# A change to a kernel

A Trainium2 kernel in Tile for eight cores. Each change is traced through the code before it is run; then its result is given, and at the end why.

## The inputs

From the reference program:

~~~python
kernel_name = 'mk_prb_d1_jaxref_r8_455eb1'
~~~

The reference program's inputs, by name, type and shape, before any split over the cores:

~~~text
L0_attn_hidden_states: bfloat16 [1, 1024, 512]
L0_attn_in_proj_w: bfloat16 [18560, 512]
L0_attn_conv_w: bfloat16 [10240, 1, 4]
L0_attn_conv_b: bfloat16 [10240]
L0_attn_dt_bias: bfloat16 [128]
L0_attn_A_log: bfloat16 [128]
L0_attn_D: bfloat16 [128]
L0_attn_norm_w: bfloat16 [8192]
L0_attn_out_proj_w: bfloat16 [512, 8192]
L0_ffn_c1_w: bfloat16 [16, 512]
L0_ffn_c2_w: bfloat16 [1792, 16]
L0_ffn_w1: bfloat16 [1792, 512]
L0_ffn_w2t: bfloat16 [1792, 512]
~~~

## The kernel

This version passes the check below.

~~~python
import concourse.bass as bass
import concourse.tile as tile
from concourse import mybir
from concourse.kernels.custom_comms.mesh import (
    tile_mesh_allgather_device,
    tile_mesh_reducescatter_device,
)
ALL8 = ("core_a", "core_b", "hbm")
BF = mybir.dt.bfloat16
F32 = mybir.dt.float32
ACT = mybir.ActivationFunctionType
ALU = mybir.AluOpType
AX = mybir.AxisListType
P = 128
HID = 512
T = 1024
NC_ = T // P
KK = HID // P
H = 16
HD = 64
DIN = 8192
GRP = 1024
INT = 224
PIECES = (2, 2, 2, 2)
LOOK = 2
GLOOK = 2
def input_shard_spec():
    return {
        "L0_attn_dt_bias": (ALL8,),
        "L0_attn_A_log": (ALL8,),
        "L0_attn_D": (ALL8,),
        "L0_attn_norm_w": (ALL8,),
        "L0_attn_out_proj_w": (None, ALL8),
        "L0_ffn_c2_w": (ALL8, None),
        "L0_ffn_w1": (ALL8, None),
        "L0_ffn_w2t": (ALL8, None),
    }
def kernel(tc, ins, outs):
    nc = tc.nc
    x_d = ins["L0_attn_hidden_states"]
    w_d = ins["L0_attn_in_proj_w"]
    cw_d = ins["L0_attn_conv_w"]
    cb_d = ins["L0_attn_conv_b"]
    out = outs[0]
    pid = nc.sync.partition_id()
    with (
        tc.sbuf_pool(name="const", bufs=1) as cst,
        tc.sbuf_pool(name="raw", bufs=1) as rawp,
        tc.sbuf_pool(name="work", bufs=2) as wk,
        tc.psum_pool(name="ps", bufs=2) as ps,
    ):
        def psA(shape, name, dt=F32):
            return ps.tile(shape, dt, name=name, tag="A", bufs=3)
        def psY(shape, name):
            return ps.tile(shape, F32, name=name, tag="Y", bufs=3)
        def psT(shape, name, dt=BF):
            return ps.tile(shape, dt, name=name, tag="T", bufs=2)
        def r2(shape, name):
            return rawp.tile(shape, BF, name=name, tag="r2", bufs=8)
        ET = mybir.EngineType
        with tc.manual_schedule(engines={ET.SP, ET.Activation}):
            nc.scalar.preload_act_table_set("natural_log_exp_and_others")
            xin = []
            def load_x(g, eng):
                t_ = wk.tile([P, 2, HID], BF, name="xin", tag="xin", bufs=4)
                eng.dma_start(out=t_[:], in_=x_d[0, g * 2 * P:(g + 1) * 2 * P, :].rearrange("(c p) k -> p c k", p=P))
                xin.append(t_)
            load_x(0, nc.scalar)
            load_x(1, nc.scalar)
            wdc = rawp.tile([32, HID], BF, name="wdc")
            wb = r2([P, 2, HID], "wb")
            wxT = cst.tile([P, KK, GRP], BF, name="wxT")
            for k in range(KK):
                nc.sync.dma_start_transpose(out=wxT[:, k, :], in_=w_d[bass.ds(pid * GRP + DIN, GRP), k * P:(k + 1) * P])
            load_x(2, nc.sync)
            load_x(3, nc.sync)
            for i in range(2):
                nc.sync.dma_start(out=wb[:, i, :], in_=w_d[bass.ds(pid * P + (2 * DIN + 1024 * i), P), :])
            nc.sync.dma_start(out=wdc[0:16, :], in_=w_d[bass.ds(pid * H + (2 * DIN + 2048), H), :])
            nc.sync.dma_start(out=wdc[16:32, :], in_=ins["L0_ffn_c1_w"][:, :])
            cwx = cst.tile([P, 8, 4], BF, name="cwx")
            cwb = cst.tile([P, 2, 4], BF, name="cwb")
            cbb = cst.tile([P, 2], BF, name="cbb")
            cbx = cst.tile([P, 8], BF, name="cbx")
            wgT = cst.tile([P, KK, GRP], BF, name="wgT")
            wbT = cst.tile([P, KK, 2, P], BF, name="wbT")
            nc.sync.dma_start(
                out=cwx[:],
                in_=cw_d[bass.ds(pid * GRP, GRP), 0, :].rearrange("(p q) k -> p q k", q=8),
            )
            nc.sync.dma_start(out=cbx[:], in_=cb_d[bass.ds(pid * GRP, GRP)].rearrange("(p q) -> p q", q=8))
            for i in range(2):
                nc.sync.dma_start(out=cwb[:, i, :], in_=cw_d[bass.ds(pid * P + (DIN + 1024 * i), P), 0, :])
                nc.sync.dma_start(out=cbb[:, i:i + 1], in_=cb_d[bass.ds(pid * P + (DIN + 1024 * i), P)].unsqueeze(1))
            for i in range(2):
                nc.sync.dma_start_transpose(out=wbT[:, :, i, :], in_=wb[:, i, :])
            c2 = rawp.tile([112, 2, 2, 16], BF, name="c2")
            for i in range(2):
                nc.sync.dma_start(out=c2[:, :, i, :], in_=ins["L0_ffn_c2_w"].rearrange("(q p) k -> p q k", q=2))
        w1T = cst.tile([P, KK, INT], BF, name="w1T")
        w2 = cst.tile([112, 2, HID], BF, name="w2")
        wo = [r2([P, GRP], "wo") for _ in range(4)]
        xres = cst.tile([P, NC_, HID // 8], BF, name="xres")
        nw = cst.tile([P, 8], BF, name="nw")
        def late_loads():
            for k in range(KK):
                nc.sync.dma_start_transpose(out=wgT[:, k, :], in_=w_d[bass.ds(pid * GRP, GRP), k * P:(k + 1) * P])
            for k in range(KK):
                nc.sync.dma_start_transpose(out=w1T[:, k, :], in_=ins["L0_ffn_w1"][:, k * P:(k + 1) * P])
            nc.sync.dma_start(out=w2[:], in_=ins["L0_ffn_w2t"].rearrange("(q p) k -> p q k", q=2))
            for mb in range(4):
                nc.sync.dma_start(out=wo[mb][:], in_=ins["L0_attn_out_proj_w"][mb * P:(mb + 1) * P, :])
            nc.sync.dma_start(out=xres[:], in_=x_d[0, :, bass.ds(pid * (HID // 8), HID // 8)].rearrange("(c p) k -> p c k", p=P))
            nc.sync.dma_start(out=nw[:], in_=ins["L0_attn_norm_w"].rearrange("(p q) -> p q", q=8))
        with tc.manual_schedule(engines={ET.Pool, ET.DVE}):
            onesf = cst.tile([P, P], F32, name="onesf")
            nc.vector.memset(onesf[:], 1.0)
            onesb = cst.tile([P, P], BF, name="onesb")
            nc.vector.memset(onesb[:], 1.0)
            def tri(name, cmp, base, pat, mult, src, dt_):
                f = cst.tile([P, P], dt_, name=name)
                nc.gpsimd.affine_select(out=f[:], in_=src[:], compare_op=cmp, fill=0.0,
                                        base=base, pattern=[[pat, P]], channel_multiplier=mult)
                return f
            ident = tri("identb", ALU.is_equal, 0, -1, 1, onesb, BF)
            alog = cst.tile([P, H], BF, name="alog")
            dtb = cst.tile([P, H], BF, name="dtb")
            dD = cst.tile([P, H], BF, name="dD")
            for t_, nm in ((dtb, "L0_attn_dt_bias"), (alog, "L0_attn_A_log"), (dD, "L0_attn_D")):
                nc.gpsimd.dma_start(out=t_[:], in_=ins[nm][:].unsqueeze(0).broadcast_to([P, H]))
            le_f = tri("lef", ALU.is_ge, 0, 1, -1, onesf, F32)
            le_b = tri("leb", ALU.is_ge, 0, 1, -1, onesb, BF)
            gt_f = tri("gtf", ALU.is_gt, 0, -1, 1, onesf, F32)
            gt_b = tri("gtb", ALU.is_gt, 0, -1, 1, onesb, BF)
            mhalf = cst.tile([P, 2], F32, name="mhalf")
            nc.gpsimd.memset(mhalf[:, 0:1], -0.5)
            nc.gpsimd.memset(mhalf[:, 1:2], 0.5)
            eps = cst.tile([P, 1], F32, name="eps")
            nc.vector.memset(eps[:], 1e-5)
            leE = cst.tile([P, P, H], BF, name="leE")
            nc.gpsimd.tensor_copy(out=leE[:], in_=le_b[:].unsqueeze(2).broadcast_to([P, P, H]))
        def cp(eng, out, in_):
            if eng is nc.scalar:
                nc.scalar.copy(out=out, in_=in_)
            else:
                eng.tensor_copy(out=out, in_=in_)
        def transpose_group(srcs, dst, width=P, eng=None, rows=P, psum=None):
            n = len(srcs)
            pt = (psum or psT)([P, n, width], "ptr", BF)
            for i, s in enumerate(srcs):
                nc.tensor.transpose(pt[0:rows, i, :], s, ident[0:s.shape[0], 0:s.shape[0]])
            cp(eng or nc.vector, dst, pt[0:rows])
        xnT = cst.tile([P, NC_, KK, P], BF, name="xnT")
        mvs = cst.tile([P, 2, 4, 2], F32, name="mvs")
        rss = cst.tile([P, 2, 4], F32, name="rss")
        nmean = cst.tile([P, 3], F32, name="nmean")
        def ln_stats(c):
            st = wk.tile([P, 6], F32, name="st")
            nc.vector.bn_stats(out=st[:], in_=xin[c // 2][:, c % 2, :])
            nc.vector.bn_aggr(out=mvs[:, c // 4, c % 4, :], in_=st[:])
        def ln_stats_act(c):
            x_ = xin[c // 2][:, c % 2, :]
            junk = wk.tile([P, GRP], BF, name="sq", bufs=1)
            nc.scalar.activation(out=junk[:, 0:HID], in_=x_, func=ACT.Copy, accum_out=nmean[:, 0:1])
            nc.scalar.activation(out=nmean[:, 1:2], in_=nmean[:, 0:1], func=ACT.Copy, scale=-1.0 / HID)
            nc.scalar.activation(out=junk[:, HID:GRP], in_=x_, func=ACT.Square, bias=nmean[:, 1:2],
                                 accum_out=nmean[:, 2:3])
            r = rss[:, c // 4, c % 4:c % 4 + 1]
            nc.scalar.activation(out=r, in_=nmean[:, 2:3], func=ACT.Ln, scale=1.0 / HID, bias=eps[:])
            nc.scalar.activation(out=r, in_=r, func=ACT.Exp, scale=-0.5)
        def ln_rstd(c, n=2):
            r = rss[:, c // 4, c % 4:c % 4 + n]
            nc.scalar.activation(out=r, in_=mvs[:, c // 4, c % 4:c % 4 + n, 1], func=ACT.Ln, bias=eps[:])
            nc.scalar.activation(out=r, in_=r, func=ACT.Exp, scale=-0.5)
        def ln_apply(c, mean=None):
            xn = xin[c // 2][:, c % 2, :]
            nc.vector.tensor_scalar(out=xn, in0=xn, scalar1=mvs[:, c // 4, c % 4, 0:1] if mean is None else mean,
                                    scalar2=rss[:, c // 4, c % 4:c % 4 + 1],
                                    op0=ALU.subtract if mean is None else ALU.add, op1=ALU.mult)
        def ln_trans(c, eng=nc.scalar, psum=None):
            xn = xin[c // 2][:, c % 2, :]
            transpose_group([xn[:, k * P:(k + 1) * P] for k in range(KK)],
                            xnT[:, c], eng=eng, psum=psum)
        def ln_trans_dma(g):
            nc.sync.dma_start_transpose(out=xnT[:, 2 * g:2 * g + 2].rearrange("p c k t -> p (c k) t"),
                                        in_=xin[g][:].rearrange("p c k -> p (c k)"))
        wdcT = cst.tile([P, KK, 32], BF, name="wdcT")
        PAD = 3
        bpre = cst.tile([P, 2, PAD + T], BF, name="bpre")
        nc.vector.memset(bpre[:, :, 0:PAD], 0.0)
        xpre = cst.tile([P, 2, 8 * (PAD + 512)], BF, name="xpre")
        def xp(q, th, a=0, b=PAD + 512):
            return xpre[:, th, q * (PAD + 512) + a:q * (PAD + 512) + b]
        nc.vector.memset(xpre[:, 0, :].rearrange("p (q t) -> p q t", q=8)[:, :, 0:PAD], 0.0)
        cwxf = cst.tile([P, 8, 4], F32, name="cwxf")
        cwbf = cst.tile([P, 2, 4], F32, name="cwbf")
        cbxf = cst.tile([P, 8], F32, name="cbxf")
        dgb = cst.tile([P, 2, 4, P], BF, name="dgb")
        BCT = cst.tile([P, 2, T], BF, name="BCT")
        Btok = cst.tile([P, NC_, P], BF, name="Btok")
        nc.vector.memset(dgb[:, 0], 0.0)
        def warm(n):
            wt = psY([P, 512], "warm")
            for _ in range(n):
                nc.tensor.matmul(wt[:], onesb[:], dgb[:, 0].rearrange("p k f -> p (k f)"), start=True, stop=True)
        def proj1(dst, lhs, th, eng):
            pp = psA([P, 512], "pp")
            for k in range(KK):
                nc.tensor.matmul(pp[:].rearrange("p (c t) -> p c t", c=4), lhs(k), xnT[:, th * 4:(th + 1) * 4, k, :],
                                 start=(k == 0), stop=(k == KK - 1))
            cp(eng, dst, pp[:])
        def proj_bc(i, th, eng):
            t0 = th * 512
            proj1(bpre[:, i, PAD + t0:PAD + t0 + 512], lambda k: wbT[:, k, i, :], th, eng)
        def proj_x(q, th, eng):
            proj1(xp(q, th, PAD), lambda k: wxT[:, k, :].rearrange("p (c q) -> p q c", q=8)[:, q, :], th, eng)
        z = cst.tile([P, NC_, H], F32, name="z")
        za = cst.tile([P, NC_, H], F32, name="za")
        dt = cst.tile([P, NC_, H], F32, name="dt")
        Ab = cst.tile([P, H], F32, name="Ab")
        a = cst.tile([P, NC_, H], F32, name="a")
        abf = cst.tile([P, NC_, H], BF, name="abf")
        edec = cst.tile([P, 3, NC_, H], F32, name="edec")
        uhl = cst.tile([P, NC_, 2, 16], BF, name="uhl")
        dtx = cst.tile([P, NC_, H, 8], BF, name="dtx")
        ex = cst.tile([P, NC_, H, 8], BF, name="ex")
        wx_ = cst.tile([P, NC_, H, 8], BF, name="wx_")
        sx = cst.tile([P, NC_, H, 8], BF, name="sx")
        dDx = cst.tile([P, H, 8], BF, name="dDx")
        zps = []
        def dt_proj():
            zp = psA([P, NC_, 32], "zp")
            zps.append(zp)
            for c in range(NC_):
                for k in range(KK):
                    nc.tensor.matmul(zp[:, c, :], xnT[:, c, k, :], wdcT[:, k, :],
                                     start=(k == 0), stop=(k == KK - 1))
        def dt_chain1():
            zp = zps[0]
            nc.vector.tensor_tensor(out=z[:], in0=zp[:, :, 0:16], in1=dtb[:].unsqueeze(1).broadcast_to([P, NC_, H]),
                                    op=ALU.add)
            nc.vector.scalar_tensor_tensor(out=za[:], in0=z[:], scalar=-1.0, in1=z[:], op0=ALU.mult, op1=ALU.min)
            nc.scalar.activation(out=Ab[:], in_=alog[:], func=ACT.Exp)
            nc.scalar.activation(out=za[:], in_=za[:], func=ACT.Exp)
            nc.scalar.activation(out=za[:], in_=za[:], func=ACT.Ln, bias=1.0)
            nc.vector.tensor_copy(out=uhl[:, :, 0, :], in_=zp[:, :, 16:32])
            nc.vector.tensor_tensor(out=uhl[:, :, 1, :], in0=zp[:, :, 16:32], in1=uhl[:, :, 0, :], op=ALU.subtract)
        def dt_chain2():
            nc.vector.scalar_tensor_tensor(out=dt[:], in0=z[:], scalar=0.0, in1=za[:], op0=ALU.max, op1=ALU.add)
            nc.vector.scalar_tensor_tensor(out=a[:], in0=dt[:], scalar=-1.0,
                                           in1=Ab[:].unsqueeze(1).broadcast_to([P, NC_, H]),
                                           op0=ALU.mult, op1=ALU.mult)
            nc.vector.tensor_copy(out=abf[:], in_=a[:])
        def decays():
            cums = psA([P, 3, NC_ * H], "cums")
            af = a[:].rearrange("p c h -> p (c h)")
            nc.tensor.matmul(cums[:, 0, :], le_f[:], af, start=True, stop=True)
            nc.tensor.matmul(cums[:, 1, :], gt_f[:], af, start=True, stop=True)
            nc.tensor.matmul(cums[:, 2, :], onesf[:], af, start=True, stop=True)
            nc.scalar.activation(out=edec[:].rearrange("p s c h -> p s (c h)"), in_=cums[:], func=ACT.Exp)
        def expand_dve():
            nc.vector.tensor_tensor(out=edec[:, 1], in0=edec[:, 1], in1=dt[:], op=ALU.mult)
        def expand():
            for t_, src in ((dtx, dt[:]), (ex, edec[:, 0]), (wx_, edec[:, 1]), (sx, edec[:, 2])):
                nc.gpsimd.tensor_copy(out=t_[:], in_=src.unsqueeze(3).broadcast_to([P, NC_, H, 8]))
            nc.gpsimd.tensor_copy(out=dDx[:], in_=dD[:].unsqueeze(2).broadcast_to([P, H, 8]))
        L = cst.tile([P, NC_, H, P], BF, name="L")
        Rs = {}
        def makeR(c, eng=nc.vector, n=1):
            R = wk.tile([P, P, H], BF, name="R", tag="r4", bufs=3)
            w = P // n
            for i in range(n):
                eng.tensor_tensor(out=R[:, i * w:(i + 1) * w], in0=leE[:, i * w:(i + 1) * w],
                                  in1=abf[:, c, :].unsqueeze(1).broadcast_to([P, w, H]), op=ALU.mult)
            Rs[c] = R
        def makeL(c, b):
            df = psY([P, 32, H], "df")
            nc.tensor.matmul(df[:].rearrange("p i h -> p (i h)"), gt_b[:],
                             Rs[c][:, b * 32:(b + 1) * 32, :].rearrange("p i h -> p (i h)"), start=True, stop=True)
            nc.scalar.activation(out=L[:, c, :, b * 32:(b + 1) * 32].rearrange("p h i -> p i h"),
                                 in_=df[:], func=ACT.Exp)
        def conv_consts(i):
            for t_, src in (((cwxf, cwx), (cbxf, cbx)), ((cwbf, cwb),))[i]:
                nc.vector.tensor_copy(out=t_[:], in_=src[:])
        def conv_diag_bc():
            for i in range(2):
                nc.gpsimd.tensor_tensor(out=dgb[:, i], in0=ident[:].unsqueeze(1).broadcast_to([P, 4, P]),
                                        in1=cwbf[:, i, :].unsqueeze(2).broadcast_to([P, 4, P]), op=ALU.mult)
        bcs = {}
        def conv_bc_pe(th, psum, parts=range(2)):
            t0 = th * 512
            for i in parts:
                pp = psum([P, 512], "pp")
                for k in range(4):
                    nc.tensor.matmul(pp[:], dgb[:, i, k, :], bpre[:, i, t0 + k:t0 + k + 512],
                                     start=(k == 0), stop=(k == 3))
                bcs[th, i] = pp
        def conv_bc_act(th):
            t0 = th * 512
            for i in range(2):
                nc.scalar.activation(out=BCT[:, i, t0:t0 + 512], in_=bcs[th, i][:], func=ACT.Silu, bias=cbb[:, i:i + 1])
        def b_trans(th):
            nc.sync.dma_start_transpose(out=Btok[:, th * 4:(th + 1) * 4, :], in_=BCT[:, 0, th * 512:(th + 1) * 512])
        def conv_x(q, th, eng=nc.vector):
            if th == 0:
                nc.gpsimd.tensor_copy(out=xp(q, 1, 0, PAD), in_=xp(q, 0, 512))
            if th == 0:
                ta, tb = (wk.tile([P, 2, 512], BF, name=n_) for n_ in ("y", "t1"))
            else:
                ta, tb = (wk.tile([P, 2, 512], BF, name=n_, tag="xin", bufs=4) for n_ in ("ta", "tb"))
            for k in range(4):
                one = dict(scalar2=cbxf[:, q:q + 1], op1=ALU.add) if k == 0 else dict(scalar2=None)
                eng.tensor_scalar(out=(ta if k < 2 else tb)[:, k % 2, :], in0=xp(q, th, k, k + 512),
                                  scalar1=cwxf[:, q, k:k + 1], op0=ALU.mult, **one)
            (nc.gpsimd if th == 0 and q in (4, 5) else eng).tensor_tensor(out=ta[:], in0=ta[:], in1=tb[:], op=ALU.add)
            nc.gpsimd.tensor_tensor(out=xp(q, th, PAD), in0=ta[:, 0, :], in1=ta[:, 1, :], op=ALU.add)
        xtall = cst.tile([P, NC_, 8, P], BF, name="xtall")
        xts = [xtall[:, c].rearrange("p q (h d) -> p q h d", h=H) for c in range(NC_)]
        xcs = [wxT[:].rearrange("p c (q d) -> p c q d", q=8),
               xpre[:, 0, 0:4 * GRP].rearrange("p (c q d) -> p c q d", c=4, q=8)]
        dgx = {}
        NQ = 4
        def silu_x(q, th, src):
            nc.scalar.activation(out=xcs[th][:, :, q, :], in_=src, func=ACT.Silu, bias=cbx[:, q:q + 1])
        def conv_silu(c, th, nq=8):
            src = xpre[:, th, :].rearrange("p (q t) -> p q t", q=8)[:, 0:nq, PAD + c * P:PAD + (c + 1) * P]
            nc.scalar.activation(out=xcs[th][:, c, 0:nq, :], in_=src, func=ACT.Silu)
        def conv_diag(q):
            if q % 2 == 0:
                dgx[q // 2] = wk.tile([P, 2, 4, P], BF, name="dgx", tag="xin", bufs=4)
            nc.gpsimd.tensor_tensor(out=dgx[q // 2][:, q % 2], in0=ident[:].unsqueeze(1).broadcast_to([P, 4, P]),
                                    in1=cwxf[:, q, :].unsqueeze(2).broadcast_to([P, 4, P]), op=ALU.mult)
        def conv_pe(q, th):
            pp = psA([P, 4, P], "pp")
            for k in range(4):
                nc.tensor.matmul(pp[:].rearrange("p c d -> p (c d)"), dgx[q // 2][:, q % 2, k, :],
                                 xp(q, th, k, k + 512), start=(k == 0), stop=(k == 3))
            silu_x(q, th, pp[:])
        def x_trans(th, cs=range(4)):
            for c in cs:
                nc.sync.dma_start_transpose(out=xtall[:, th * 4 + c], in_=xcs[th][:, c].rearrange("p q d -> p (q d)"))
        uT = cst.tile([P, 2, P], BF, name="uT")
        c2T = cst.tile([P, 2, 112], BF, name="c2T")
        c2r = rawp.tile([112, 2, 4, 32], BF, name="c2r")
        woT = cst.tile([P, 8, HID], BF, name="woT")
        nwf = cst.tile([P, 8], F32, name="nwf")
        def ffn_weights():
            nc.sync.dma_start_transpose(out=uT[:], in_=uhl[:].rearrange("p c i k -> p (c i k)"))
            transpose_group([c2r[:, q].rearrange("p r k -> p (r k)") for q in range(2)], c2T[:], width=112)
        def c2_repeat():
            for q in range(2):
                nc.gpsimd.tensor_copy(out=c2r[:, q], in_=c2[:, q].rearrange("p i k -> p (i k)").unsqueeze(1)
                                      .broadcast_to([112, 4, 32]))
        def out_weights(qs):
            if 0 in qs:
                nc.vector.tensor_copy(out=nwf[:], in_=nw[:])
            for q in qs:
                pt = psT([P, 4, P], "ptr")
                for mb in range(4):
                    nc.tensor.transpose(pt[:, mb, :], wo[mb][:].rearrange("p (c q) -> p q c", q=8)[:, q, :], ident[:])
                nc.vector.tensor_scalar(out=woT[:, q, :], in0=pt[:].rearrange("p a b -> p (a b)"),
                                        scalar1=nwf[:, q:q + 1], scalar2=None, op0=ALU.mult)
        def bch(t_, n=8):
            return t_.unsqueeze(1).broadcast_to([P, n, H, 8])
        Ds = {c: {} for c in range(NC_)}
        piece_of = [(p, j, n) for p, n in enumerate(PIECES) for j in range(n)]
        state = {"part": None}
        def rms(c):
            D = Ds[c]
            ms = wk.tile([P, 1], F32, name="ms")
            rr = wk.tile([P, 2], F32, name="rr")
            nc.gpsimd.tensor_scalar(out=ms[:], in0=D["ssq"][:], scalar1=1.0 / GRP, scalar2=1e-5,
                                    op0=ALU.mult, op1=ALU.add)
            nc.gpsimd.tensor_tensor(out=rr[:], in0=ms[:].broadcast_to([P, 2]), in1=mhalf[:], op=ALU.pow)
            D["rr"] = rr
        def state_decay(c):
            if 0 < c < NC_ - 1:
                Sd = wk.tile([P, 8, H, 8], BF, name="Sd", bufs=1)
                nc.gpsimd.tensor_tensor(out=Sd[:], in0=Ds[c]["S"][:], in1=bch(sx[:, c]), op=ALU.mult)
                Ds[c]["Sd"] = Sd
        def cross(c):
            if c == 0:
                return
            t1 = wk.tile([P, 8, H, 8], BF, name="t1")
            for hf in range(2):
                cs = psY([P, 4, H, 8], "cs")
                qs = slice(hf * 4, (hf + 1) * 4)
                nc.tensor.matmul(cs[:].rearrange("p q h d -> p (q h d)"), BCT[:, 1, c * P:(c + 1) * P],
                                 Ds[c]["S"][:, qs].rearrange("p q h d -> p (q h d)"),
                                 start=True, stop=True)
                nc.vector.tensor_tensor(out=t1[:, qs], in0=cs[:], in1=bch(ex[:, c], 4), op=ALU.mult)
                if hf == 0 and c < NC_ - 2:
                    ytrans_pe(c - 1)
            Ds[c]["u"] = t1
        def cross_add(c):
            if c > 0:
                t1 = Ds[c]["u"]
                nc.vector.tensor_tensor(out=t1[:], in0=t1[:], in1=Ds[c]["Dx"], op=ALU.add)
        def ffn_scale(c):
            D = Ds[c]
            hs = wk.tile([P, INT], BF, name="hs")
            nc.vector.tensor_scalar(out=hs[:], in0=D["hm"][:], scalar1=D["rr"][:, 1:2], scalar2=None, op0=ALU.mult)
            D["hs"] = hs
        def new_state(c):
            if c == NC_ - 1:
                return
            D = Ds[c]
            Snew = wk.tile([P, 8, H, 8], BF, name="Sst")
            for hf in range(2):
                dS = psY([P, 512], "dS")
                qs = slice(hf * 4, (hf + 1) * 4)
                nc.tensor.matmul(dS[:], Btok[:, c, :], D["xw"][:, qs].rearrange("p q h d -> p (q h d)"),
                                 start=True, stop=True)
                nc.scalar.copy(out=Snew[:, qs].rearrange("p q h d -> p (q h d)"), in_=dS[:])
            Ds[c + 1]["S"] = Snew
        def state_add(c):
            if 0 < c < NC_ - 1:
                Snew = Ds[c + 1]["S"]
                nc.vector.tensor_tensor(out=Snew[:], in0=Snew[:], in1=Ds[c]["Sd"][:], op=ALU.add)
        def ydiag(c, hf):
            D = Ds[c]
            if hf == 0:
                D["y"] = wk.tile([P, 8, H, 8], BF, name="y")
            y = D["y"]
            Yd = psY([P, 8, 8, 8], "Yd")
            for h in range(8):
                nc.tensor.matmul(Yd[:, h], L[:, c, hf * 8 + h, :], D["xs"][:, :, hf * 8 + h, :],
                                 start=True, stop=True)
            hs = slice(hf * 8, (hf + 1) * 8)
            nc.scalar.copy(out=y[:, :, hs, :].rearrange("p q h d -> p h q d"), in_=Yd[:])
        def ygate(c):
            D = Ds[c]
            y = D["y"]
            nc.vector.tensor_tensor(out=y[:], in0=y[:], in1=(D["u"][:] if c > 0 else D["Dx"]), op=ALU.add)
            nc.vector.tensor_tensor(out=y[:], in0=y[:], in1=D["sg"][:], op=ALU.mult)
        def ysquare(c):
            D = Ds[c]
            sq = wk.tile([P, GRP], BF, name="sq", bufs=1)
            D["ssq"] = wk.tile([P, 1], F32, name="ssq")
            nc.scalar.activation(out=sq[:], in_=D["y"][:].rearrange("p q h d -> p (q h d)"), func=ACT.Square,
                                 accum_out=D["ssq"][:])
        def ytrans_pe(c):
            D = Ds[c]
            yf = D["y"][:].rearrange("p q h d -> p (q h d)")
            pt = psT([P, 8, P], "ptr")
            for q in range(8):
                nc.tensor.transpose(pt[:, q, :], yf[:, q * P:(q + 1) * P], ident[:])
            D["yTp"] = pt
        def ytrans_act(c):
            D = Ds[c]
            D["yT"] = wk.tile([P, 8, P], BF, name="yT")
            nc.scalar.copy(out=D["yT"][:], in_=D["yTp"][:])
        def ytrans(c):
            ytrans_pe(c)
            ytrans_act(c)
        def htrans(c):
            D = Ds[c]
            D["hT"] = wk.tile([112, 2, P], BF, name="hT")
            transpose_group([D["hs"][:, q * 112:(q + 1) * 112] for q in range(2)], D["hT"][:], rows=112, eng=nc.scalar)
        def outproj(c, steps=range(10)):
            D = Ds[c]
            for q in steps:
                if q == 0:
                    D["p1"] = psA([P, HID], "p1")
                if q < 8:
                    nc.tensor.matmul(D["p1"][:], D["yT"][:, q, :], woT[:, q, :], start=(q == 0),
                                     stop=(q == 7 and c >= NC_ - 2))
                else:
                    nc.tensor.matmul(D["p1"][:], D["hT"][:, q - 8, :], w2[:, q - 8, :], start=False, stop=(q == 9))
        def ffn_trans(c, eng):
            D = Ds[c]
            D["hT"] = wk.tile([112, 2, P], BF, name="hT")
            transpose_group([D["hm"][:, q * 112:(q + 1) * 112] for q in range(2)], D["hT"][:], rows=112, eng=eng)
        def ffn_out(c, evac=True):
            D = Ds[c]
            p2 = psA([P, HID], "p2")
            for q in range(2):
                nc.tensor.matmul(p2[:], D["hT"][:, q, :], w2[:, q, :], start=(q == 0), stop=(q == 1))
            D["p2"] = p2
            if evac:
                ffn_evac(c)
        def ffn_evac(c):
            D = Ds[c]
            D["F"] = wk.tile([P, HID], F32, name="F", tag="xin", bufs=4)
            nc.scalar.copy(out=D["F"][:], in_=D["p2"][:])
        def part_sum(c):
            D = Ds.pop(c)
            pc, j, n = piece_of[c]
            if j == 0:
                state["part"] = wk.tile([P, n, HID], BF, name="part")
            part = state["part"]
            nc.vector.scalar_tensor_tensor(out=part[:, j, :], in0=D["p1"][:], scalar=D["rr"][:, 0:1], in1=D["F"][:],
                                           op0=ALU.mult, op1=ALU.add)
            return (c - j, n, part) if j == n - 1 else None
        def ytrans2(c):
            D = Ds[c]
            yf = D["y"][:].rearrange("p q h d -> p (q h d)")
            D["yT"] = wk.tile([P, 8, P], BF, name="yT")
            for i, e in ((0, nc.scalar), (1, nc.vector)):
                transpose_group([yf[:, q * P:(q + 1) * P] for q in range(4 * i, 4 * i + 4)],
                                D["yT"][:, 4 * i:4 * i + 4, :], eng=e)
        def part_out(c):
            D = Ds.pop(c)
            p1 = D["p1"]
            pc, j, n = piece_of[c]
            if j == 0:
                state["part"] = wk.tile([P, n, HID], BF, name="part")
            part = state["part"]
            nc.scalar.activation(out=part[:, j, :], in_=p1[:], func=ACT.Copy, scale=D["rr"][:, 0:1])
            return (c - j, n, part) if j == n - 1 else None
        def xscale(c):
            D = Ds[c]
            xt = xts[c]
            D["xs"] = r2([P, 8, H, 8], "xs")
            nc.vector.tensor_tensor(out=D["xs"][:], in0=xt, in1=bch(dtx[:, c]), op=ALU.mult)
            if c < NC_ - 1:
                D["xw"] = r2([P, 8, H, 8], "xw")
                (nc.vector if c == 0 else nc.gpsimd).tensor_tensor(out=D["xw"][:], in0=xt, in1=bch(wx_[:, c]),
                                                                   op=ALU.mult)
        def dscale(c):
            Ds[c]["Dx"] = xts[c]
            nc.gpsimd.tensor_tensor(out=xts[c], in0=xts[c], in1=bch(dDx[:]), op=ALU.mult)
        def gmat_pe(c):
            tsl = slice(c * P, (c + 1) * P)
            gm = psT([P, P], "gm", F32)
            nc.tensor.matmul(gm[:], BCT[:, 0, tsl], BCT[:, 1, tsl], start=True, stop=True)
            Ds[c]["gm"] = gm
        def gmat_dve(c):
            Gm = wk.tile([P, P], BF, name="Gm")
            nc.vector.tensor_tensor(out=Gm[:], in0=Ds[c]["gm"][:], in1=le_b[:], op=ALU.mult)
            nc.vector.tensor_tensor(out=L[:, c], in0=L[:, c],
                                    in1=Gm[:].unsqueeze(1).broadcast_to([P, H, P]), op=ALU.mult)
        def gmat(c):
            gmat_pe(c)
            gmat_dve(c)
        def gate(c, hf):
            D = Ds[c]
            if hf == 0:
                D["sg"] = r2([P, 8, H, 8], "sg")
            gp = psA([P, 8, 8, 8], "gp")
            for k in range(KK):
                nc.tensor.matmul(gp[:].rearrange("p h d q -> p (h d q)"), xnT[:, c, k, :],
                                 wgT[:, k, hf * 512:(hf + 1) * 512], start=(k == 0), stop=(k == KK - 1))
            nc.scalar.activation(out=D["sg"][:, :, hf * 8:(hf + 1) * 8, :].rearrange("p q h d -> p h d q"),
                                 in_=gp[:], func=ACT.Silu)
        def ffn(c):
            ffn_pe(c)
            ffn_dve(c)
        def ffn_pe(c):
            fp = psA([P, 2, INT], "fp")
            for k in range(KK):
                nc.tensor.matmul(fp[:, 0, :], xnT[:, c, k, :], w1T[:, k, :],
                                 start=(k == 0), stop=(k == KK - 1))
            r = slice(c % 4 * 32, c % 4 * 32 + 32)
            nc.tensor.matmul(fp[:, 1, :], uT[r, c // 4, :], c2T[r].rearrange("p q c -> p (q c)"),
                             start=True, stop=True)
            Ds[c]["fp"] = fp
        def ffn_dve(c):
            fp = Ds[c]["fp"]
            mx = wk.tile([P, 7], F32, name="mx")
            iv = fp[:, 1, :].rearrange("p (b s) -> p b s", s=32)
            nc.vector.tensor_reduce(out=mx[:], in_=iv, axis=AX.X, op=ALU.max)
            mk = wk.tile([P, 7, 32], BF, name="mk")
            nc.vector.tensor_tensor(out=mk[:], in0=iv, in1=mx[:].unsqueeze(2).broadcast_to([P, 7, 32]), op=ALU.is_ge)
            hm = wk.tile([P, INT], BF, name="hm", bufs=3)
            nc.vector.scalar_tensor_tensor(out=hm[:], in0=fp[:, 0, :], scalar=0.0,
                                           in1=mk[:].rearrange("p b s -> p (b s)"), op0=ALU.max, op1=ALU.mult)
            Ds[c]["hm"] = hm
        GROUPS = [list(range(8))]
        def reduce_piece(c0, n, part):
            mine = wk.tile([P, n, HID // 8], BF, name="mine")
            every = wk.tile([P, n, 8, HID // 8], BF, name="every")
            block = tc.collective(replica_groups=GROUPS, shared_outs=[mine[:], every[:]], shared_ins=[part[:]], sems=1)
            cc = block.__enter__()
            inc = cc.remote_dma_broadcast_einops(
                mine[:], part[:], remote_sem=cc.sems[0], reduce="R p c (S f) -> S p c f", op=ALU.add, sizes={"S": 8})
            return c0, n, part, mine, every, block, cc, inc
        def gather_piece(c0, n, part, mine, every, block, cc, inc):
            nc.gpsimd.tensor_tensor(out=mine[:], in0=mine[:], in1=xres[:, c0:c0 + n], op=ALU.add)
            inc += cc.remote_dma_broadcast_einops(
                every[:], mine[:], remote_sem=cc.sems[0], repeat="R p c f -> S p c R f", sizes={"S": 8})
            cc.wait_inc(cc.sems[0], inc, acquire=[every[:]], acquire_for_writing=[part[:]])
            block.__exit__(None, None, None)
            return c0, n, every[:]
        def store_piece(c0, n, every):
            nc.sync.dma_start(
                out=out[0, c0 * P:(c0 + n) * P, :].rearrange("(c p) m -> p c m", p=P),
                in_=every.rearrange("p c r f -> p c (r f)"))
        TAIL = ((NC_ - 4, 2), (NC_ - 2, 1), (NC_ - 1, 1))
        F8 = HID // 8
        def open_last():
            E = {}
            every = [wk.tile([P, 2, 8, F8], BF, name="every") for _ in range(2)]
            E["every"] = [every[0][:], every[1][:, 0:1], every[1][:, 1:2]]
            box = [wk.tile([P, 2, 9, F8], BF, name="box", tag="r4", bufs=3) for _ in range(2)]
            E["box"] = [box[0][:], box[1][:, 0:1], box[1][:, 1:2]]
            mine = [wk.tile([P, 2, F8], BF, name="mine") for _ in range(2)]
            E["sum"] = [mine[0][:], mine[1][:, 0:1], mine[1][:, 1:2]]
            for j, (c0, n) in enumerate(TAIL):
                nc.gpsimd.tensor_copy(out=E["box"][j][:, :, 8, :], in_=xres[:, c0:c0 + n])
            E["block"] = tc.collective(replica_groups=GROUPS, sems=2 * len(TAIL),
                                       shared_outs=[e[:] for e in every] + [b[:, :, 0:8, :] for b in box])
            E["cc"] = E["block"].__enter__()
            return E
        def send_last(E, j, part):
            cc = E["cc"]
            dst = E["box"][j][:, :, 0:8, :]
            inc = cc.remote_dma_broadcast_einops(dst, part, remote_sem=cc.sems[2 * j],
                                                 rearrange="R p c (S f) -> S p c R f", sizes={"S": 8})
            cc.wait_inc(cc.sems[2 * j], inc, acquire=[dst])
        def sum_last(E, j):
            with nc.allow_low_precision(reason="the slice is rounded once, to the output's type"):
                nc.vector.tensor_reduce(out=E["sum"][j], in_=E["box"][j].rearrange("p c r f -> p c f r"),
                                        axis=AX.X, op=ALU.add)
        def spread_last(E, j):
            cc = E["cc"]
            inc = cc.remote_dma_broadcast_einops(E["every"][j], E["sum"][j], remote_sem=cc.sems[2 * j + 1],
                                                 repeat="R p c f -> S p c R f", sizes={"S": 8})
            cc.wait_inc(cc.sems[2 * j + 1], inc, acquire=[E["every"][j]])
        def close_last(E):
            E["block"].__exit__(None, None, None)
        V, A = nc.vector, nc.scalar
        man = tc.manual_schedule(engines={ET.Pool, ET.PE, ET.Activation, ET.DVE, ET.SP})
        with man:
            warm(15)
            for c in range(2):
                ln_stats(c)
            ln_stats_act(3)
            ln_rstd(0)
            ln_stats(2)
            ln_rstd(2, 1)
            ln_apply(0)
            ln_trans(0)
            ln_apply(1)
            ln_trans(1)
            ln_apply(3, nmean[:, 1:2])
            ln_apply(2)
            ln_trans(3, V, psA)
            ln_trans(2, V, psA)
            proj_x(0, 0, A)
            for c in range(4, 6):
                ln_stats(c)
            ln_rstd(4, 2)
            proj_x(1, 0, A)
            for c in range(6, 8):
                ln_stats(c)
            ln_rstd(6, 2)
            proj_x(2, 0, A)
            ln_apply(4)
            ln_apply(5)
            ln_trans_dma(2)
            conv_consts(0)
            proj_x(3, 0, A)
            ln_apply(6)
            ln_apply(7)
            ln_trans_dma(3)
            late_loads()
            proj_x(4, 0, A)
            transpose_group([wdc[:, k * P:(k + 1) * P] for k in range(KK)], wdcT[:], width=32, eng=A)
            conv_x(0, 0)
            proj_bc(0, 0, A)
            proj_bc(1, 0, A)
            proj_x(5, 0, A)
            conv_x(1, 0)
            conv_x(2, 0)
            c2_repeat()
            proj_x(6, 0, A)
            dt_proj()
            dt_chain1()
            proj_x(7, 0, A)
            dt_chain2()
            makeR(0, n=4)
            rest = [lambda i=i: proj_bc(i, 1, A) for i in range(2)]
            rest += [lambda q=q: proj_x(q, 1, V if q in (1, 3, 5) else A) for q in range(8)]
            rest.pop(0)()
            rest.pop(0)()
            makeR(1)
            conv_consts(1)
            makeR(2)
            for c in range(NC_):
                for b in range(4):
                    makeL(c, b)
                    if c > 0 and rest and (b == 1 or b == 3 and c % 2 == 0):
                        rest.pop(0)()
                if c == 0:
                    decays()
                    expand_dve()
                if c + 3 < NC_:
                    makeR(c + 3, nc.gpsimd if c == 0 else V)
                conv_x((c + 3) % 8, (c + 3) // 8)
                if c == 2:
                    conv_diag_bc()
                if c == 4:
                    ffn_weights()
                if c == 5:
                    expand()
                if c >= 6:
                    conv_bc_pe(0, psA if c == 6 else psY, [c - 6])
                if c >= 5:
                    out_weights({5: [0], 6: [1, 2], 7: [3, 4]}[c])
            assert not rest
            conv_silu(0, 0)
            x_trans(0, [0])
            conv_x(3, 1)
            for q in range(NQ, 8):
                conv_diag(q)
            conv_bc_act(0)
            b_trans(0)
            gate(0, 0)
            ffn_pe(0)
            conv_silu(1, 0)
            x_trans(0, [1])
            gate(0, 1)
            ffn_dve(0)
            gmat(0)
            xscale(0)
            dscale(0)
            gate(1, 0)
            conv_silu(2, 0)
            x_trans(0, [2])
            ffn_pe(1)
            gmat(1)
            gate(1, 1)
            xscale(1)
            conv_silu(3, 0)
            x_trans(0, [3])
            ffn_dve(1)
            conv_pe(4, 1)
            red = gat = sto = None
            for c in range(NC_ - 2):
                o = c > 0
                state_decay(c)
                new_state(c)
                if o:
                    ysquare(c - 1)
                    rms(c - 1)
                cross(c)
                cross_add(c)
                state_add(c)
                if c > 1:
                    red = part_out(c - 2)
                if red:
                    gat = reduce_piece(*red)
                    red = None
                ydiag(c, 0)
                if o:
                    ytrans_act(c - 1)
                if c == 0:
                    conv_silu(0, 1, NQ)
                    conv_pe(5, 1)
                    out_weights([5])
                gate(c + GLOOK, 0)
                ydiag(c, 1)
                if c == 0:
                    conv_pe(6, 1)
                    conv_silu(1, 1, NQ)
                    out_weights([6])
                    conv_pe(7, 1)
                    out_weights([7])
                if o:
                    ffn_scale(c - 1)
                ygate(c)
                dscale(c + 1)
                ffn_pe(c + LOOK)
                gate(c + GLOOK, 1)
                if o:
                    htrans(c - 1)
                gmat_pe(c + LOOK)
                if c < NC_ - 3:
                    ffn_dve(c + LOOK)
                    gmat_dve(c + LOOK)
                    xscale(c + LOOK)
                if c == 0:
                    conv_silu(2, 1, NQ)
                    conv_silu(3, 1, NQ)
                    x_trans(1)
                    conv_bc_pe(1, psA)
                    conv_bc_act(1)
                    b_trans(1)
                if sto:
                    store_piece(*sto)
                    sto = None
                if gat:
                    sto = gather_piece(*gat)
                    gat = None
                if 0 < c < NC_ - 3:
                    outproj(c - 1)
            c = NC_ - 2
            ysquare(c - 1)
            state_decay(c)
            cross(c)
            outproj(c - 2, range(4))
            ytrans(c - 1)
            rms(c - 1)
            new_state(c)
            gmat_dve(c + 1)
            xscale(c + 1)
            dscale(c + 1)
            if sto:
                store_piece(*sto)
                sto = None
            ends = open_last()
            outproj(c - 2, range(4, 10))
            ffn_trans(c, A)
            state_add(c)
            ffn_scale(c - 1)
            ydiag(c, 0)
            ydiag(c, 1)
            htrans(c - 1)
            cross_add(c)
            ffn_dve(c + 1)
            cross(c + 1)
            ydiag(c + 1, 0)
            ffn_out(c, False)
            ffn_trans(c + 1, A)
            red = part_out(c - 2)
            assert red is None
            ygate(c)
            outproj(c - 1, range(4))
            ydiag(c + 1, 1)
            ffn_evac(c)
            outproj(c - 1, range(4, 10))
            cross_add(c + 1)
            _, _, part = part_out(c - 1)
            send_last(ends, 0, part[:])
            ygate(c + 1)
            ytrans2(c)
            ffn_out(c + 1, False)
            ysquare(c)
            rms(c)
            outproj(c, range(4))
            ffn_evac(c + 1)
            ytrans2(c + 1)
            outproj(c, range(4, 8))
            ysquare(c + 1)
            part_sum(c)
            part = state["part"]
            send_last(ends, 1, part[:, 0:1])
            rms(c + 1)
            sum_last(ends, 0)
            spread_last(ends, 0)
            outproj(c + 1, range(8))
            store_piece(*TAIL[0], ends["every"][0])
            part_sum(c + 1)
            send_last(ends, 2, part[:, 1:2])
            sum_last(ends, 1)
            spread_last(ends, 1)
            store_piece(*TAIL[1], ends["every"][1])
            sum_last(ends, 2)
            spread_last(ends, 2)
            close_last(ends)
            store_piece(*TAIL[2], ends["every"][2])
~~~

## The check

Each version is built for the chip and then run in the instruction-level simulator with its race detector on. The run must end, and the outputs must be finite and agree with the reference within bounds. A version can fail by a data race, a semaphore race, a deadlock, NaN or inf, wrong values, a read of memory that it has not written, or a refusal by the build. The simulator fills memory that was never written with NaN and refuses most reads of bytes that still belong to an earlier tile. Tile gives a tile its slot at its first write; tiles of one tag take their slots in the order in which the code first writes them, while other ready work may be reordered; a deadlock over slots is found when the kernel is built.

## Change 1, to the kernel above

~~~diff
--- before.py
+++ after.py
@@ -726,6 +726,7 @@
             x_trans(0, [3])
             ffn_dve(1)
             conv_pe(4, 1)
+            out_weights([5, 6, 7])
             red = gat = sto = None
             for c in range(NC_ - 2):
                 o = c > 0
@@ -748,15 +749,12 @@
                 if c == 0:
                     conv_silu(0, 1, NQ)
                     conv_pe(5, 1)
-                    out_weights([5])
                 gate(c + GLOOK, 0)
                 ydiag(c, 1)
                 if c == 0:
                     conv_pe(6, 1)
                     conv_silu(1, 1, NQ)
-                    out_weights([6])
                     conv_pe(7, 1)
-                    out_weights([7])
                 if o:
                     ffn_scale(c - 1)
                 ygate(c)
~~~

### Trace

1. The diff, hunk by hunk.
 - Hunk 1 adds `out_weights([5, 6, 7])` after `conv_pe(4, 1)` and before the chunk loop. Per q it makes one `psT` tile (tag "T", bufs=2), four PE transposes reading `wo[0..3]` (tag "r2", bufs=8), and one DVE `tensor_scalar` into `woT[:, q, :]`.
 - Hunk 2 removes the calls for 5, 6 and 7 from trip c == 0. No shape, semaphore or index changes.

2. Are the operands ready at the new place? `wo` is loaded in `late_loads()`. `nwf` is written under `if 0 in qs`, in `out_weights([0])` at c == 5 of the L loop. `ident` is written at the start. Rows 5 to 7 of `woT` are first read in `outproj(0)` at trip c=1. Values are sound, and PE writes to PSUM with DVE reading it is legal.

3. Does the order of "T" tiles change? Before the change: gm(0), gm(1), ptr5, ptr6, ptr7, gm(2). After it: the same sequence. What changes is where ptr5 to ptr7 stand against other PE and DVE work. Both engines are listed in `man`, so each queue keeps code order.

4. PE queue around the new place: ffn_pe(1), gm(1), gate(1,1), conv_pe(4,1), transposes for ptr5, ptr6 and ptr7, then `new_state(0)` (two dS matmuls reading `D["xw"]`), then `ydiag(0, 0)`.
 DVE queue: gmat_dve(1), the xs write of `xscale(1)`, ffn_dve(1), then `tensor_scalar` for 5, 6 and 7.

5. T slots by hand. gm(0) and gm(1) are released by the first DVE op of gmat_dve(0) and gmat_dve(1), both ahead of xs(1). So ptr5 and ptr6 take the two slots. ptr7 needs ptr5 released, and ptr5's only reader is the DVE `tensor_scalar` for q=5. That instruction stands behind xs(1) on DVE. The question becomes whether xs(1) can start before ptr7.

6. r2 slots, in order of first write: wb (1), wo[0..3] (2 to 5), sg0 from `gate(0, 0)` (6), xs0 (7) and xw0 (8) from `xscale(0)`, sg1 from `gate(1, 0)` (9), xs1 (10), xw1 (11). There are 8 slots. wb is released once the two `wbT` transposing DMAs have read it, which leaves one slot for sg1. The live tiles when xs1 needs a slot are then wo[0], wo[1], wo[2], wo[3], sg0, xs0, xw0 and sg1, exactly 8. The pool is full.

7. Who can free one of those eight?
 - xw0: its only reader is `new_state(0)` on PE, behind ptr7.
 - xs0: its readers are `ydiag(0, 0)` and `ydiag(0, 1)`, behind ptr7.
 - sg0: read by `ygate(0)` on DVE, behind xs1 itself.
 - sg1: read by `ygate(1)`, later still.
 - wo[mb]: the last reader is the q=7 transpose, which is ptr7's own work. Its mb=0 transpose is ptr7's first write and needs the T slot.
 None is released by anything ahead of ptr7 on PE.

8. The loop closes: the PE ptr7 transpose waits for DVE `tensor_scalar(5)`; DVE stands at xs1, waiting for an r2 slot; every r2 slot waits for PE at or past ptr7, or for DVE past xs1. `man` lists DVE, and `xscale(1)` is coded before `out_weights`, so xs1 cannot be passed over.

9. Did the former order escape this? PE went from conv_pe(4,1) to `new_state(0)` with no T tile between. Its A tiles did not need DVE past xs1: fp(1) kept one of 3 slots until ffn_dve(1), and the gp and pp tiles turned over in the other two through ACT. dS needs a Y slot, Btok and xw0 only. So xw0 was released, xs1 took its slot, and DVE moved on before ptr5. This confirms that the three-tile burst behind `xscale(1)` and in front of `new_state(0)` is what matters: two tiles fit in T and the third does not.

10. Remaining places. The bank rule is kept because live PSUM tiles have separate banks, and Tile orders the PE writes against the DVE reads. No semaphore or collective line is touched. SBUF size is unchanged.

11. Weighing: data, legality and space are clean. The slot cycle across tags "T" and "r2" involves only fixed queue orders and exact slot counts, so it holds on every schedule. The forecast is a deadlock over slots, most likely found while the kernel is built.

Verdict before the run: it deadlocks (chance of passing: 4 in 100).

### Result

The version deadlocked.

~~~text
concourse.bass_interp.DeadlockException: Deadlock detected!
Tile ptr_880 (needed by I-881, InstMatmult from kernel.py::360) is waiting for a slot of tag 'T' of pool 'ps' (bufs=2); all of that tag's slots are held by ptr_868, ptr_874.
Tile xs_850 (needed by I-851, InstTensorTensor from kernel.py::515) is waiting for a slot of tag 'r2' of pool 'raw' (bufs=8); all of that tag's slots are held by sg_787, sg_824, wo_150, wo_151, wo_152, wo_153, xs_819, xw_821.
If the tiles on a line above must be live at the same time, raise bufs= for their tag or give some of them another tag.
Core 0, ins I-853, InstTensorTensor from kernel.py::518 deadlocked waiting for instruction I-851, InstTensorTensor from kernel.py::515 to start in instruction I-853
Core 0, ins I-857, InstTensorReduce from kernel.py::562 deadlocked waiting for instruction I-851, InstTensorTensor from kernel.py::515 to start in instruction I-857
Core 0, ins I-859, InstTensorTensor from kernel.py::564 deadlocked waiting for instruction I-857, InstTensorReduce from kernel.py::562 to complete in instruction I-859
Core 0, ins I-861, InstTensorScalarPtr from kernel.py::566 deadlocked waiting for instruction I-859, InstTensorTensor from kernel.py::564 to complete in instruction I-861
Core 0, ins I-873, InstTensorScalarPtr from kernel.py::361 deadlocked waiting for instruction I-861, InstTensorScalarPtr from kernel.py::566 to start in instruction I-873
Core 0, ins I-879, InstTensorScalarPtr from kernel.py::361 deadlocked waiting for instruction I-873, InstTensorScalarPtr from kernel.py::361 to start in instruction I-879
Core 0, ins I-882, InstMatmult from kernel.py::360 deadlocked waiting for instruction I-881, InstMatmult from kernel.py::360 to start in instruction I-882
Core 0, ins I-883, InstMatmult from kernel.py::360 deadlocked waiting for instruction I-882, InstMatmult from kernel.py::360 to start in instruction I-883
Core 0, ins I-884, InstMatmult from kernel.py::360 deadlocked waiting for 
~~~

## Trying a fix

Steps 5 to 8 found this fault: ptr_880 is ptr7, and I-881 is its first transpose; it waits for ptr_868, whose reader I-873 stands behind I-851, the write of xs_850. The hoisted call must precede `xscale(1)`, so that wo_150 to wo_153 free r2 slots first.

~~~diff
--- before.py
+++ after.py
@@ -722,4 +722,5 @@
             gmat(1)
             gate(1, 1)
+            out_weights([5, 6, 7])
             xscale(1)
             conv_silu(3, 0)
@@ -727,5 +728,4 @@
             ffn_dve(1)
             conv_pe(4, 1)
-            out_weights([5, 6, 7])
             red = gat = sto = None
             for c in range(NC_ - 2):
~~~

DVE now scales rows 5, 6 and 7 behind `gmat_dve(1)`, which asks for no r2 slot, so ptr7 gets the slot of ptr5. Its transposes are the last reads of the four `wo` tiles, and xs1 then has four slots to come. Tags T and r2 keep their write order and size. The remaining risk is a cycle over the A tiles, but fp(1) still holds one of three and the others drain through ACT. Chance of passing: 94 in 100.

The patched version passed the check.

The pass confirms that this order closes no cycle, over the A tiles either; the patched version was not run on a chip. The patch cures the fault and keeps all three groups ahead of the loop. It gives up having the xs write of `xscale(1)` and `ffn_dve(1)` ahead of their scaling on DVE. "The hoisted call must precede `xscale(1)`" is too strong: by the code, moving q=5 alone would do, though no run tested that.

## Why change 1 failed

The rule, from the code and the message: each queue keeps its written order, and a tile waits at its first write for a released slot. A slot wait is therefore safe only if its release does not stand behind that wait. In the first kernel `new_state(0)` and both halves of `ydiag(0, ...)` preceded the third transpose group on PE, so r2 slots came free without it.

On a chip. The build stops while the instructions are being ordered, so no program exists and nothing reaches a chip.

The trace in hindsight. The forecast was right, and by the right cause. Steps 5 to 8 decided it, and they hold. Step 4 rightly leaves the xw write of `xscale(1)` out of the DVE queue, because that write is on Pool. Step 9, that the former order escaped, agrees with the first kernel's pass; its account of A-slot turnover is not shown by a run by itself.

To carry over. When work that takes slots of a small PSUM tag is moved earlier on PE, count its tiles against `bufs`, then check whether the DVE readers that free them stand behind a write waiting for a slot whose release comes later on PE.
